# A change to a kernel

A Trainium2 kernel in raw Bass. Each change is traced through the code before it is run; then its result is given, and at the end why.

## The inputs

The reference program's inputs, by name, type and shape:

~~~text
x: float32 [4096, 256]
src: int32 [65536]
dst: int32 [65536]
edge_attr_16: float32 [65536, 16]
edge_weight: float32 [65536]
L0_gnn_vn_emb0: float32 [256]
L0_gnn_We: float32 [5, 16, 256]
L0_gnn_be: float32 [5, 256]
L0_gnn_W1: float32 [5, 256, 512]
L0_gnn_b1: float32 [5, 512]
L0_gnn_W2: float32 [5, 512, 256]
L0_gnn_b2: float32 [5, 256]
L0_gnn_bn_g: float32 [5, 256]
L0_gnn_bn_b: float32 [5, 256]
L0_gnn_bn_m: float32 [5, 256]
L0_gnn_bn_v: float32 [5, 256]
L0_gnn_Wv1: float32 [4, 256, 256]
L0_gnn_bv1: float32 [4, 256]
L0_gnn_vn_g: float32 [4, 256]
L0_gnn_vn_b: float32 [4, 256]
L0_gnn_vn_m: float32 [4, 256]
L0_gnn_vn_v: float32 [4, 256]
L0_gnn_Wv2: float32 [4, 256, 256]
L0_gnn_bv2: float32 [4, 256]
L1_gnn_W_rel: float32 [256, 256]
L1_gnn_b_rel: float32 [256]
L1_gnn_W_root: float32 [256, 256]
L1_gnn_gamma: float32 [256]
L1_gnn_beta: float32 [256]
L2_gnn_W: float32 [256, 256]
L2_gnn_att_src: float32 [8, 32]
L2_gnn_att_dst: float32 [8, 32]
L2_gnn_bias: float32 [256]
L3_gnn_W1: float32 [256, 256]
L3_gnn_b1: float32 [256]
L3_gnn_W2: float32 [256, 256]
L3_gnn_b2: float32 [256]
L3_gnn_W3: float32 [256, 256]
L3_gnn_b3: float32 [256]
~~~

## The kernel

This version passes the check below. Parts that the changes do not touch are left out, as marked.

~~~python
import numpy as np
import concourse.bass as bass
from concourse import mybir
from contextlib import ExitStack
F32 = mybir.dt.float32
I32 = mybir.dt.int32
ALU = mybir.AluOpType
ACT = mybir.ActivationFunctionType
AX = mybir.AxisListType
P = 128
N = 4096
D = 256
# ... lines 13 to 16 left out
HEADS = 8
# ... lines 18 to 28 left out
GW = D + HEADS
AW = D + HEADS + 1
RW = AW + 3
# ... lines 32 to 35 left out
def build(nc, x, src, dst, edge_attr, edge_weight, vn_emb0, We, be, W1, b1, W2, b2, bn_g, bn_b, bn_m, bn_v,
# ... lines 37 to 39 left out
    with ctx:
# ... lines 41 to 51 left out
        H = sb("H", [P, NB * D])
        AGG = sb("AGG", [P, NB * AW])
        Y = sb("Y", [P, NB * D])
# ... lines 55 to 58 left out
        S = sb("S", [P, U, P])
# ... lines 60 to 87 left out
        tab = sb("tab", [P, 2, GW])
# ... lines 89 to 93 left out
        stats = sb("stats", [P, NB, 6])
# ... lines 95 to 154 left out
        f_tab, f_stored = sem("f_tab"), sem("f_stored")
# ... lines 156 to 193 left out
        def copied(o, i):
            return nc.vector.tensor_scalar(o, i, 1.0, None, ALU.mult)
# ... lines 196 to 244 left out
        def edge_pass(kind, k, loads=None, first_work=None, first_dve=None, side=None):
            with nc.Block() as block:
# ... lines 247 to 298 left out
                def _(dve):
                    nc.vector.memset(AGG[:, :], 0.0)
# ... lines 301 to 307 left out
                    def add_sums():
                        b = nc.s_assert_within(dve.snap(last_blk), 0, NB - 1,
                                               skip_runtime_bounds_check_because="a unit's block")
                        a = AGG[:, bass.ds(b * AW, D)]
# ... lines 312 to 332 left out
        def message_pass(l, loads, loads_behind, first_work, w2, own_loads, next_be):
            Hc, Hn = (H, Y) if l % 2 == 0 else (Y, H)
            tmp = shared[:, 8 * D:9 * D]
            def block_of(t, b, pitch=D):
                return t[:, bass.ds(b * pitch, D)]
            def a_block(b):
                return nc.s_assert_within(b, 0, NB - 1, skip_runtime_bounds_check_because="a block of the octet")
            with nc.Block() as block:
# ... lines 341 to 439 left out
                def _(act):
                    nc.scalar.copy(whole(AGG, D, AW), whole(Hc)).then_inc(sums_start, 1)
# ... lines 442 to 456 left out
                    def move(n, b1, b2):
                        act.wait_ge(f_tab, n)
                        if next_be is not None:
                            act.dma_start(tables[(l + 1) % 2][bass.ds(b2 * P, P), :], tab[:, 0, 0:D]
                                          ).then_inc(f_stored, 16)
                        else:
                            act.dma_start(tab[:, 0, 0:D], x[bass.ds(b1 * P, P), :]).then_inc(f_stored, 16)
                    def norm_step(b):
                        if next_be is None:
                            k = act.snap(nn_act)
                            act.wait_ge(n_tab, k)
                            act.dma_start(tables[(l + 1) % 2][bass.ds(b * P, P), :], tab[:, 1, 0:D]
# ... lines 469 to 505 left out
                    else:
# ... lines 507 to 510 left out
                        act.dma_start(tables[(l + 1) % 2][(NB - 1) * P:NB * P, :], tab[:, 1, 0:D]
# ... lines 512 to 519 left out
                def _(dve):
# ... lines 521 to 530 left out
                    def add_sums():
                        a = block_of(AGG, last(), AW)
# ... lines 533 to 536 left out
                    def put_in(n, b):
                        dve.wait_ge(f_turned, n)
                        copied(tin[:, 0, :], block_of(AGG, b, AW)).then_inc(f_in, 1)
                    def normalise(b):
                        k = dve.snap(nn_dve)
                        hn = block_of(Hn, b)
# ... lines 543 to 545 left out
                        nc.vector.tensor_scalar(hn, hn, mv[:, 0, 0:1], rstd[:, 0:1], ALU.subtract, ALU.mult)
                        dve.drain()
                        dve.wait_ge(n_stored, k * 16)
                        copied(tab[:, 1, 0:D], hn).then_inc(n_tab, 1)
                        dve.drain()
                        dve.reg_add(nn_dve, nn_dve, 1)
                    def finish(n, b, before):
                        hn = block_of(Hn, b)
                        if next_be is None:
                            normalise(before)
                        if next_be is not None:
                            nc.vector.scalar_tensor_tensor(hn, tmp, 0.0, block_of(Hc, b), ALU.max, ALU.add)
                            dve.drain()
                            dve.wait_ge(f_stored, n * 16)
                            nc.vector.tensor_tensor(tab[:, 0, 0:D], hn, next_be[:, :], ALU.add).then_inc(f_tab, 1)
                            nc.vector.tensor_tensor(hn, hn, vn[:, :], ALU.add)
                        else:
                            nc.vector.tensor_tensor(hn, tmp, block_of(Hc, b), ALU.add)
                            dve.drain()
                            dve.wait_ge(f_stored, n * 16)
                            nc.vector.tensor_tensor(hn, hn, tab[:, 0, 0:D], ALU.add).then_inc(f_tab, 1)
                            dve.drain()
                            nc.vector.bn_stats(stats[:, 0, :], hn)
                            dve.drain()
                            nc.vector.bn_aggr(mv[:, 0, :], stats[:, 0, :]).then_inc(n_in, 1)
# ... lines 571 to 630 left out
        def conv_pass(n, k, bias, w, loads=None):
            final = n == 2
            def block_of(t, b, pitch=D):
                return t[:, bass.ds(b * pitch, D)]
            def a_block(b):
                return nc.s_assert_within(b, 0, NB - 1, skip_runtime_bounds_check_because="a block of the octet")
            with nc.Block() as block:
# ... lines 638 to 671 left out
                                    if u % 4 == 0:
                                        pe.wait_ge(onehot_ready, c + u + 4)
                                    ins = nc.tensor.matmul(psA[:, 0:D], S[:, u, :], ring[:, q, 0:D],
                                                           start=(u == 0), stop=(u == U - 1))
                                    if u == 0 and first:
                                        ins.then_inc(octet_free, 1)
                                    if u % 4 == 3:
                                        ins.then_inc(onehot_used, 4)
                                pe.reg_add(npe, npe, U)
                            unit(True)
                            with pe.If(cnt > 1):
                                with pe.Fori(1, cnt):
                                    m = pe.snap(nf_pe)
                                    unit(False)
                                    if not final:
                                        turn(m)
                                        result(m)
                                    pe.reg_add(nf_pe, nf_pe, 1)
                    if not final:
                        m = pe.snap(nf_pe)
                        turn(m)
                        result(m)
                        pe.drain()
                        pe.sem_inc(f_turned, 1)
                        pe.sem_inc(f_result, 1)
                    pe.reg_add(nf_pe, nf_pe, 2)
                @block.scalar
                def _(act):
                    nc.scalar.copy(whole(AGG, D, AW), whole(Y)).then_inc(sums_start, 1)
                    act.reg_mov(done_act[0], 0)
                    act.reg_mov(done_act[1], 0)
                    def copy(m):
                        if final:
                            act.wait_ge(f_in, m)
                            nc.scalar.activation(rstd[:, 0:1], mv[:, 0, 1:2],
                                                 ACT.Sqrt, bias=eps[:, 0:1]).then_inc(f_copied, 1)
                        else:
                            act.wait_ge(f_turned, m + 1)
                            nc.scalar.activation(tT[:, 0, :], psT[:, 0:D], ACT.Relu).then_inc(f_copied, 1)
                    def move(m, b):
                        act.wait_ge(f_tab, m)
                        act.dma_start((out if final else tables[(n + 1) % 2])[bass.ds(b * P, P), :], tab[:, 0, 0:D]
                                      ).then_inc(f_stored, 16)
                    with act.Fori(0, NG) as i:
                        for ob in range(OB):
                            lo, cnt = span_of(act, OB * i + ob)
                            next_indices(act, k, i, ob)
                            with act.If(cnt > 1):
                                with act.Fori(1, cnt) as j:
                                    m = act.snap(nf_act)
                                    copy(m)
                                    move(m, a_block(act.snap(done_act[0])))
                                    act.reg_mov(done_act[0], a_block(lo + j - 1))
                                    act.reg_add(nf_act, nf_act, 1)
                    m = act.snap(nf_act)
                    copy(m)
                    move(m, a_block(act.snap(done_act[0])))
                    if not final:
                        act.drain()
                        act.sem_inc(f_copied, 1)
                    move(m + 1, NB - 1)
                    act.reg_add(nf_act, nf_act, 2)
                    act.wait_ge(f_stored, act.snap(nf_act) * 16)
                    act.sem_inc(loads_seen, 1)
                @block.vector
                def _(dve):
                    nc.vector.memset(psA[:, 0:D], 0.0)
                    dve.reg_mov(last_blk, 0)
                    dve.reg_mov(done_dve[0], 0)
                    if final:
                        nc.vector.tensor_tensor(whole(H), whole(H), over(bias), ALU.add)
                    dve.drain()
                    dve.wait_ge(sums_start, L + n + 1)
                    def last():
                        return a_block(dve.snap(last_blk))
                    def dinv_of(b):
                        return dinv[:, bass.ds(b, 1)]
                    def add_sums():
                        a = block_of(AGG, last(), AW)
                        return nc.vector.tensor_tensor(a, a, psA[:, 0:D], ALU.add)
# ... lines 752 to 760 stand in the diff
                            dve.wait_ge(f_turned, m)
                            nc.vector.scalar_tensor_tensor(tin[:, 0, :], a, dinv_of(b), bias, ALU.mult, ALU.add
                                                           ).then_inc(f_in, 1)
                    def finish(m, b):
                        if final:
                            dve.wait_ge(f_copied, m)
# ... lines 767 to 773 stand in the diff
                            dve.wait_ge(f_result, m)
                            nc.vector.tensor_scalar(block_of(Y, b), psO[:, 0:D], dinv_of(b), None, ALU.mult
                                                    ).then_inc(f_used, 1)
                            dve.drain()
                            dve.wait_ge(f_stored, m * 16)
                            copied(tab[:, 0, 0:D], block_of(Y, b)).then_inc(f_tab, 1)
                    with dve.Fori(0, NG) as i:
                        for ob in range(OB):
                            h = OB * i + ob
                            lo, cnt = span_of(dve, h)
                            def unit(blk):
                                c = dve.snap(nd)
                                one_hots(dve, h, blk, c, 0)
                                dve.wait_ge(onehot_used, c + U)
                                dve.wait_ge(unit_added, c + U)
                                add_sums().then_inc(unit_added, U)
                                one_hots(dve, h, blk, c, 1)
                                dve.reg_add(nd, nd, U)
                            unit(lo)
                            dve.reg_mov(last_blk, lo)
                            with dve.If(cnt > 1):
                                with dve.Fori(1, cnt) as j:
                                    m = dve.snap(nf_dve)
                                    b = a_block(lo + j)
                                    unit(b)
                                    dve.drain()
                                    finish(m, a_block(dve.snap(done_dve[0])))
                                    put_in(m, last())
                                    dve.reg_mov(done_dve[0], last_blk)
                                    dve.reg_mov(last_blk, b)
                                    dve.reg_add(nf_dve, nf_dve, 1)
                                    dve.drain()
                    c = dve.snap(nd)
                    m = dve.snap(nf_dve)
                    dve.wait_ge(onehot_used, c + U)
                    dve.wait_ge(unit_added, c + U)
                    add_sums()
                    dve.drain()
                    finish(m, a_block(dve.snap(done_dve[0])))
                    dve.drain()
                    put_in(m, last())
                    finish(m + 1, last())
                    dve.drain()
                    if not final:
                        dve.sem_inc(f_in, 1)
                    dve.reg_add(nf_dve, nf_dve, 2)
        def attention_pass(k, loads):
            W = 3 * 2 * HEADS
            W2 = 2 * HEADS
            PW = 3 * HEADS + 1
            found = small[:, 0:U * W2].rearrange("p (u h) -> p u h", u=U)
            zeros = stk_f[:, 3 * U * P // 2:2 * U * P].bitcast(BF16)[:, 0:U * W]
            turnedS = [psE[:, 512 * g:512 * g + 256].bitcast(BF16) for g in range(2)]
            sT, dT = psE[:, 1024:1024 + P], psE[:, 1024 + P:1024 + 2 * P]
            runT, lastT = psE[:, 1536:1536 + P], psE[:, 1536 + P:1536 + 2 * P]
            GT, DT = GTp[:, P:2 * P], DTp[:, P:2 * P]
            AR = 2 * U
            hot_sets = [flat(t[:, :, :]).bitcast(BF16).rearrange("p (u e) -> p u e", u=U) for t in (tin, tT, tT2)]
            offsets = [small2[:, U * n:U * n + U] for n in range(3)]
            picks_b = scale_row[:, 0:MT * PW // 2].bitcast(BF16).rearrange("p (t w) -> p t w", w=PW)
            rest_f = flat(picks[:, :, :])[:, 0:P].rearrange("p (t h) -> p t h", h=HEADS)
            FLAG = 2.0 ** 126
            shift_now, shift_new, decay = vn[:, :], be_in[:, :], be_row[:, :]
            am, ad = flat(a_max[:, :, :]), flat(a_dst[:, :, :])
            def heads(t):
                return t.rearrange("p (b h) -> p b h", h=HEADS)
            def high(ap):
                halves = ap.bitcast(BF16).rearrange("p (e two) -> p e two", two=2)
                return halves[:, :, 1:2].rearrange("p e o -> p (e o)")
            def sums_bank(eng, c):
                start = nc.s_assert_within((c & U) * (512 // U), 0, 512,
                                           skip_runtime_bounds_check_because="0 or 512")
                return psAT[:, bass.ds(eng.snap(start), AW)]
            def in_range(b):
                return nc.s_assert_within(b, 0, NB - 1, skip_runtime_bounds_check_because="a block of the octet")
            def step_on(i, n):
                if isinstance(i, int):
                    return i + n
                return nc.s_assert_within(i + n, 0, NG - 1, skip_runtime_bounds_check_because="below NG") if n else i
            def ahead(i, ob, by, work):
# ... lines 854 to 865 left out
            with nc.Block() as block:
# ... lines 867 to 910 left out
                def _(pe):
# ... lines 912 to 978 left out
                    def step(i, ob, picking):
                        h = OB * i + ob
                        n = 2 * (i + 1) + ob
                        def sums(c, first, u0, u1):
                            bank = sums_bank(pe, c)
                            for u in range(u0, u1):
# ... lines 985 to 989 left out
                                ins = nc.tensor.matmul(bank, S_att[ob if first else OB][:, u, :],
                                                       ring[:, AR + U * (ob % 2) + u, 0:AW],
# ... lines 992 to 1122 left out
                def _(dve):
# ... lines 1124 to 1127 left out
                    nc.vector.tensor_copy(a_max[:, :, :], whole(AGG, HEADS, AW, D))
                    nc.vector.memset(psT[:, 0:AW], 0.0)
# ... lines 1130 to 1142 left out
                    def scan(n):
# ... lines 1144 to 1147 left out
                        with dve.If(uns > 0):
# ... lines 1149 to 1151 left out
                            with dve.Fori(1, P) as s:
                                nc.vector.tensor_tensor(pen[:, :], DT, DTp[:, bass.ds(P - s, P)], ALU.is_equal)
                                dve.drain()
                                nc.vector.tensor_scalar(pen[:, :], pen[:, :], 1.0, BIG, ALU.subtract, ALU.mult)
# ... lines 1156 to 1162 left out
                                nc.vector.tensor_tensor(last[:, :], last[:, :], pen[:, :], ALU.mult)
                                dve.drain()
                        with dve.Else():
# ... lines 1166 to 1168 left out
                            nc.vector.tensor_scalar(pen[:, :], pen[:, :], -BIG, None, ALU.mult)
# ... lines 1170 to 1172 left out
                        nc.vector.tensor_tensor(run[:, :], run[:, :], last[:, :], ALU.mult).then_inc(runs_ready, 1)
                        number(n + 1)
                    def split_picks(n):
# ... lines 1176 to 1179 left out
                        nc.vector.tensor_scalar(picks_b[:, :, PW - 1:PW],
                                                lastT.rearrange("p (t h) -> p t h", h=HEADS)[:, :, 0:1],
                                                FLAG, None, ALU.mult)
# ... lines 1183 to 1219 left out
                    def new_shift():
                        nc.vector.tensor_tensor(shift_new, am, ad, ALU.add)
                        dve.drain()
                        nc.vector.scalar_tensor_tensor(shift_new, shift_new, 0.2, shift_new, ALU.mult, ALU.max)
# ... lines 1224 to 1229 left out
                    def rescale(i):
# ... lines 1231 to 1235 left out
                        def unit(b, first):
                            f = decay[:, bass.ds(b * HEADS, HEADS)]
                            a = AGG[:, bass.ds(b * AW, D)].rearrange("p (h c) -> p h c", h=HEADS)
                            nc.vector.tensor_tensor(a, a, f.unsqueeze(2).to_broadcast([P, HEADS, C]), ALU.mult)
                            a = AGG[:, bass.ds(b * AW + D, HEADS)]
                            nc.vector.tensor_tensor(a, a, f, ALU.mult)
                        units(dve, lo, count, unit)
                        dve.drain()
                    def add_sums():
# ... lines 1245 to 1247 left out
                        a = AGG[:, bass.ds(in_range(dve.snap(last_blk)) * AW, AW)]
# ... lines 1249 to 1267 left out
                    def exponents(i, ob):
# ... lines 1269 to 1276 left out
                        nc.vector.scalar_tensor_tensor(al[:, :, :], al[:, :, :], 0.2, al[:, :, :],
                                                       ALU.mult, ALU.max)
# ... lines 1279 to 1281 left out
                    def step(i, ob, picking):
# ... lines 1283 to 1285 left out
                        for g in range(2):
                            r = row_slots(ob)[:, 4 * g:4 * g + 4, :]
                            hv = r[:, :, 0:D].rearrange("p u (h c) -> p u h c", h=HEADS)
                            nc.vector.tensor_tensor(
                                hv, hv, r[:, :, D:GW].unsqueeze(3).to_broadcast([P, 4, HEADS, C]),
                                ALU.mult).then_inc(weighed, 4)
# ... lines 1292 to 1326 left out
                    nc.vector.memset(whole(AGG, HEADS, AW, D), 1.0)
                    nc.vector.memset(whole(AGG, 1, AW, GW), 0.0)
                    nc.vector.tensor_tensor(shift_now, am, ad, ALU.add)
                    dve.drain()
                    nc.vector.scalar_tensor_tensor(shift_now, shift_now, 0.2, shift_now, ALU.mult, ALU.max)
# ... lines 1332 to 1482 left out
        with nc.Block() as block:
            @block.sync
            def _(sp):
# ... lines 1486 to 1489 left out
                sp.dma_start(AGG[:, 0:NO * P].rearrange("p (h v) -> p h v", v=P),
# ... lines 1491 to 1521 left out
            def _(act):
# ... lines 1523 to 1525 left out
                for c in range(4):
                    act.dma_start(whole(H)[:, 8 * c:8 * c + 8, :],
                                  x.rearrange("(b p) f -> p b f", p=P)[:, 8 * c:8 * c + 8, :]).then_inc(x_in[c], 16)
            @block.vector
            def _(dve):
# ... lines 1531 to 1539 left out
                nc.vector.memset(ring[:, :, AW - 1:RW], 1.0)
# ... lines 1541 to 1576 left out
        on_vector([
# ... lines 1578 to 1587 left out
            lambda: nc.vector.tensor_scalar(mixed, last_of, -1.0, NB - 1.0, ALU.mult, ALU.add),
            lambda: nc.vector.scalar_tensor_tensor(last_of, mixed, flag, last_of, ALU.mult, ALU.add),
            lambda: nc.vector.scalar_tensor_tensor(mixed, first_of, flag, first_of, ALU.mult, ALU.subtract),
            lambda: nc.vector.tensor_tensor(last_of, last_of, mixed, ALU.add),
            lambda: nc.vector.tensor_scalar_add(last_of, last_of, 1.0),
            lambda: nc.vector.scalar_tensor_tensor(mixed, last_of, float(NB), mixed, ALU.mult, ALU.subtract),
# ... lines 1594 to 1663 left out
        with nc.Block() as block:
# ... lines 1665 to 1670 left out
            def _(dve):
# ... lines 1672 to 1676 left out
                for c in range(4):
                    dve.wait_ge(x_in[c], 16)
                    nc.vector.tensor_tensor(blocks(Y, c), blocks(H, c), over(be_row[:, :], 8), ALU.add
                                            ).then_inc(table_made, 1)
                dve.wait_ge(features_in, 16)
                for hp in range(NO // 2):
                    if hp % 8 == 4:
                        nc.vector.tensor_tensor(blocks(H, hp // 8), blocks(H, hp // 8), over(vn[:, :], 8), ALU.add)
                    ea = AGG[:, 2 * P * hp:2 * P * hp + 2 * P]
# ... lines 1686 to 1733 left out
            def _(sp):
# ... lines 1735 to 1738 left out
                for c in range(4):
                    sp.wait_ge(table_made, c + 1)
                    sp.dma_start(node_view[:, 8 * c:8 * c + 8, :], whole(Y)[:, 8 * c:8 * c + 8, :]
# ... lines 1742 to 1753 left out
        def layer(l, last_layer):
# ... lines 1755 to 1764 left out
            def first_pe(pe):
                if not last_layer:
                    now = H if l % 2 == 0 else Y
# ... lines 1768 to 1792 left out
            def first_dve(dve):
# ... lines 1794 to 1799 left out
                chain(lambda: nc.vector.tensor_copy(ab, we_rep[:, :]),
# ... lines 1801 to 1803 left out
                      lambda: nc.vector.tensor_scalar(a, ab, wpart[:, 0:1], None, ALU.mult),
                      lambda: nc.vector.scalar_tensor_tensor(a, bb, wpart[:, 1:2], a, ALU.mult, ALU.add))
                nc.vector.scalar_tensor_tensor(we_stk[:, :], c, wpart[:, 2:3], a, ALU.mult, ALU.add
                                               ).then_inc(we_split, 1)
                dve.wait_ge(roots, l + 1)
                chain(lambda: nc.vector.reciprocal(rows[:, 0, :], rows[:, 0, :]),
                      lambda: nc.vector.tensor_tensor(scale_row[:, :], rows[:, 0, :], rows[:, 1, :], ALU.mult),
                      lambda: nc.vector.tensor_tensor(bias_row[:, :], rows[:, 4, :], rows[:, 2, :], ALU.subtract),
                      lambda: nc.vector.tensor_tensor(bias_row[:, :], bias_row[:, :], scale_row[:, :], ALU.mult),
                      lambda: nc.vector.tensor_tensor(bias_row[:, :], bias_row[:, :], rows[:, 3, :], ALU.add),
                      lambda: nc.vector.tensor_tensor(w2[:, :, :], w2[:, :, :], over(scale_row[:, :], 4), ALU.mult))
                if last_layer:
                    return
                chain(lambda: nc.vector.reciprocal(vrows[:, 0, :], vrows[:, 0, :]),
                      lambda: nc.vector.tensor_tensor(scale_row[:, :], vrows[:, 0, :], vrows[:, 1, :], ALU.mult),
                      lambda: nc.vector.tensor_tensor(vrows[:, 2, :], vrows[:, 4, :], vrows[:, 2, :], ALU.subtract),
                      lambda: nc.vector.tensor_tensor(vrows[:, 2, :], vrows[:, 2, :], scale_row[:, :], ALU.mult),
# ... lines 1821 to 1824 left out
                nc.vector.tensor_scalar(vtT, psT[:, 0:D], 1.0, None, ALU.mult).then_inc(vn_dve, 1)
                dve.wait_ge(vn_pe, VPE * l + 3)
                chain(lambda: nc.vector.tensor_tensor(vtin, psO[:, 0:D], scale_row[:, :], ALU.mult),
# ... lines 1828 to 1830 left out
                nc.vector.tensor_scalar(vtT, psT[:, 0:D], 1.0, None, ALU.mult).then_inc(vn_dve, 1)
# ... lines 1832 to 1839 left out
        def block_stats(b):
            return nc.vector.bn_stats(flat(stats[:, :, :])[:, bass.ds(b * 6, 6)] if not isinstance(b, int)
                                      else stats[:, b, :], blk(AGG, b, D, AW))
# ... lines 1843 to 1851 left out
        def layer_norm(store=None, t=AGG, pitch=AW):
# ... lines 1853 to 1855 left out
            with nc.Block() as block:
                @block.vector
                def _(dve):
                    for b in range(NB):
                        ins = nc.vector.bn_aggr(mv[:, b, :], stats[:, b, :])
# ... lines 1861 to 1864 left out
                    nc.vector.scalar_tensor_tensor(shift[:, :], mv[:, :, 0:1].rearrange("p b o -> p (b o)"), -1.0,
                                                   rstd[:, :], ALU.mult, ALU.mult)
                    dve.drain().then_inc(norm_ready, 1)
                    for b in range(0, NB, 2):
                        nc.vector.tensor_scalar(H[:, D * b:D * b + D], t[:, pitch * b:pitch * b + D],
                                                mv[:, b, 0:1], rstd[:, b:b + 1], ALU.subtract, ALU.mult
                                                ).then_inc(norm_done, 1)
                @block.scalar
                def _(act):
# ... lines 1874 to 1877 left out
                    for b in range(1, NB, 2):
                        nc.scalar.activation(H[:, D * b:D * b + D], t[:, pitch * b:pitch * b + D], ACT.Identity,
# ... lines 1880 to 1882 left out
                def _(sp):
                    if store:
                        for c in range(4):
# ... lines 1886 to 1888 left out
                            sp.dma_start(store[:, b:b + NB // 4, :], whole(H)[:, b:b + NB // 4, :]
# ... lines 1890 to 1917 left out
        H, Y = Y, H
# ... lines 1919 to 1957 left out
        def root_start(act):
            for t in (root_copied, root_done, root_used):
                act.sem_inc(t, 1)
            nc.scalar.copy(flat(tin[:, :, :]), H[:, 0:2 * D]).then_inc(root_in, 1)
# ... lines 1962 to 1979 left out
        def root_act(act, i, ob):
# ... lines 1981 to 1984 left out
            if ob == 3:
                nc.scalar.copy(flat(tin[:, :, :]), pair(H, i + 1)).then_inc(root_in, 1)
        def root_dve(dve, i, ob):
            if ob == 3:
                dve.wait_ge(root_done, i + 2)
                nc.vector.tensor_tensor(pair(Y, i).rearrange("p (b f) -> p b f", f=D),
# ... lines 1991 to 1995 left out
        def pre_second(dve, b, q):
            return copied(tin[:, q, :], blk(AGG, b, D, AW))
        def to_agg(dve, b, q):
            return nc.vector.tensor_tensor(blk(AGG, b, D, AW), result_of(q), blk(Y, b), ALU.add)
        node_phase(0, pre_second, to_agg, sum_rows=lambda b: blk(AGG, b, D, AW))
# ... lines 2001 to 2003 left out
        def sums(b0, b1):
            return rows_of(AGG, b0, b1, AW)
        on_vector([lambda: nc.vector.tensor_scalar(scale_row[:, :], psA[:, 0:D], 1.0 / N, None, ALU.mult)])
# ... lines 2007 to 2009 left out
        with nc.Block() as block:
            @block.vector
            def _(dve):
# ... lines 2013 to 2016 left out
                for r, scores in ((0, D), (1, D + HEADS)):
                    nc.vector.tensor_tensor(prod, hT[:, :, 0:D], att_rows[:, r:r + 1, :].to_broadcast([P, 2, D]),
                                            ALU.mult)
# ... lines 2020 to 2030 left out
            def _(act):
                for g in range(NB // GRP):
# ... lines 2033 to 2036 left out
                    nc.scalar.activation(rows_of(Y, GRP * g, GRP * g + GRP), sums(GRP * g, GRP * g + GRP), ACT.Square
                                         ).then_inc(squared, 1)
            @block.tensor
            def _(pe):
                for b in range(NB):
                    if b % GRP == 0:
                        pe.wait_ge(squared, b // GRP + 1)
                    nc.tensor.matmul(psV[:, 0:D], ones[:, :], Y[:, D * b:D * b + D],
# ... lines 2045 to 2047 left out
        on_vector([lambda: nc.vector.reciprocal(scale_row[:, :], scale_row[:, :]),
                   lambda: nc.vector.tensor_tensor(scale_row[:, :], scale_row[:, :], rows[:, 0, :], ALU.mult)])
        def relu(e, b0, b1):
            return e.tensor_scalar(sums(b0, b1), sums(b0, b1), 0.0, None, ALU.max)
        def add_h(e, b0, b1):
            return e.tensor_tensor(sums(b0, b1), sums(b0, b1), rows_of(H, b0, b1), ALU.add)
        def relu_add(e, b0, b1):
            if e is nc.vector:
                return e.scalar_tensor_tensor(sums(b0, b1), sums(b0, b1), 0.0, rows_of(H, b0, b1), ALU.max, ALU.add)
# ... lines 2057 to 2059 left out
        on_both(lambda e, b0, b1: e.tensor_tensor(sums(b0, b1), sums(b0, b1), over(scale_row[:, :], b1 - b0),
                                                  ALU.mult),
# ... lines 2062 to 2064 left out
        def pre_h(dve, b, q):
            return copied(tin[:, q, :], blk(H, b))
        def post_att(dve, b, q):
            r = result_of(q, GW + HEADS)
            nc.vector.tensor_copy(blk(flat(a_dst[:, :, :]), b, HEADS, HEADS), r[:, GW:GW + HEADS])
            return copied(blk(AGG, b, GW, AW), r[:, 0:GW])
        def store_att(sp, b, q):
            t = att_table[bass.ds(b * P, P), :] if not isinstance(b, int) else att_table[b * P:b * P + P, :]
            return sp.dma_start(t, blk(AGG, b, GW, AW))
# ... lines 2074 to 2078 left out
        den, count = whole(AGG, HEADS, AW, D), whole(AGG, 1, AW, GW)
# ... lines 2080 to 2084 left out
        def weigh_rows(e, b0, b1):
            r = sums(b0, b1).rearrange("p b (h c) -> p b h c", h=HEADS)
            return e.tensor_tensor(r, r, inverse[:, b0:b1, :].unsqueeze(3).to_broadcast([P, b1 - b0, HEADS, C]),
                                   ALU.mult)
# ... lines 2089 to 2096 left out
        def post_conv(dve, b, q):
            return nc.vector.tensor_scalar(blk(Y, b), result_of(q), dv(b), None, ALU.mult)
        def table_conv(pool, b, q):
            return nc.gpsimd.tensor_copy(tab[:, q, 0:D], blk(Y, b))
        def store_conv(sp, b, q):
            return sp.dma_start(node_rows(b), tab[:, q, 0:D])
# ... lines 2103 to 2126 left out
~~~

## The check

Each version is built for the chip and then run in the instruction-level simulator with its race detector on. The run must end, and the outputs must be finite and agree with the reference within bounds. A version can fail by a data race, a semaphore race, a deadlock, NaN or inf, wrong values, a read of memory that it has not written, or a refusal by the build. The simulator fills memory that was never written with NaN and refuses most reads of bytes that still belong to an earlier tile.

## Change 1, to the kernel above

~~~diff
--- before.py
+++ after.py
@@ -752,9 +752,11 @@
                     def put_in(m, b):
                         a = block_of(AGG, b, AW)
                         if final:
-                            nc.vector.scalar_tensor_tensor(a, a, dinv_of(b), block_of(H, b), ALU.mult, ALU.add)
+                            y = block_of(Y, b)
                             dve.drain()
-                            nc.vector.bn_stats(stats[:, 0, :], a)
+                            nc.vector.scalar_tensor_tensor(y, a, dinv_of(b), block_of(H, b), ALU.mult, ALU.add)
+                            dve.drain()
+                            nc.vector.bn_stats(stats[:, 0, :], y)
                             dve.drain()
                             nc.vector.bn_aggr(mv[:, 0, :], stats[:, 0, :]).then_inc(f_in, 1)
                         else:
@@ -767,7 +769,7 @@
                             nc.vector.reciprocal(rstd[:, 0:1], rstd[:, 0:1])
                             dve.drain()
                             dve.wait_ge(f_stored, m * 16)
-                            nc.vector.tensor_scalar(tab[:, 0, 0:D], block_of(AGG, b, AW),
+                            nc.vector.tensor_scalar(tab[:, 0, 0:D], block_of(Y, b),
                                                     mv[:, 0, 0:1], rstd[:, 0:1],
                                                     ALU.subtract, ALU.mult).then_inc(f_tab, 1)
                         else:
~~~

### Trace

1. Hunk one, `put_in` with `final` set: a view `y = block_of(Y, b)` is named, a drain is added before `scalar_tensor_tensor`, its output moves from `a` (AGG) to `y`, and `bn_stats` reads `y`. Hunk two, `finish` with `final` set: `tensor_scalar` into `tab[:, 0, 0:D]` reads `block_of(Y, b)` instead of `block_of(AGG, b, AW)`. Buffers: Y, AGG, H, stats, tab. No semaphore, bank or loop bound is altered.

2. Shapes and addresses. Y is `[P, NB * D]`, and `block_of(t, b, pitch=D)` gives columns b·256 to b·256+255. For b = 0 that is 0..255, for b = 16 it is 4096..4351, and for b = 31 it is 7936..8191, the end of Y with N/P = 32 blocks. The reader in hunk two uses the same default pitch, so writer and reader name the same bytes. AGG keeps pitch AW where it is read. The register b already indexes H at pitch D in the old line.

3. Operand rules. `scalar_tensor_tensor` now takes `a` and H from SBUF with `dinv_of(b)` as a [P,1] scalar and writes Y in SBUF. All of them span 128 partitions from partition 0, so the two-input quadrant hazard on VectorE does not arise. The output no longer overlaps an input, which is the easier case.

4. Who else reads Y in this pass? ACT begins with `nc.scalar.copy(whole(AGG, D, AW), whole(Y)).then_inc(sums_start, 1)`. Could DVE overwrite Y block 0 while ACT still reads it? DVE runs `dve.wait_ge(sums_start, L + n + 1)` before its loop; with n = 2 that is L + 3. Each message pass and each conv pass shows one such increment, so the third conv copy supplies L + 3. The increment rides on the copy and fires at its completion, so the ACT read is finished first. The printed ACT stores and PE operands of the final pass use `tab`, S, ring and psA, not Y.

5. Is Y written before `finish` reads it? First trip in the first octet with cnt > 1: `done_dve[0]` is 0, so `finish(m, 0)` is a filler call and reads Y block 0. Pass n = 1 wrote that block through `tensor_scalar(block_of(Y, b), psO[:, 0:D], ...)`, so the data are finite and old. The filler row goes to out block 0, and the real row follows later: `done_act[0]` becomes lo + j - 1, which is 0 for lo = 0 and j = 1, so the second move rewrites it. The order between those two stores is unchanged, since DVE waits `f_stored` at m·16 before refilling tab and ACT waits on f_tab before the next move.

6. First trip, write after read: `finish` reads Y block 0, then `put_in(m, last())` with last = 0 writes Y block 0. Does anything part them? The Trainium skill says same-engine order needs more than the per-op flush when data depend. The added `dve.drain()` stands directly between the two, so this closes.

7. Read after write on AGG. `unit(b)` calls `add_sums()` on block `last()`; the following `dve.drain()` precedes `finish`, and a further drain precedes the fused op. At the tail, `add_sums(); dve.drain()` does the same.

8. Middle trip, say last = 6, b = 7, done = 5. `finish(m, 5)` reads Y block 5, written one trip earlier, with the drain after the write, the one before `bn_stats`' successor, and the trip-ending drain between. Then `put_in` writes block 6, drains, `bn_stats` reads block 6, drains, and `bn_aggr` writes mv and increments f_in. The previous `tensor_scalar` that read mv and rstd is drained before this, so ACT's next rstd write after f_in cannot catch it.

9. Last trips. `finish(m, done)`, drain, `put_in(m, 31)`, `finish(m + 1, 31)`. There is no drain between the last two calls, but Y block 31 is followed by two drains inside `put_in`, and mv reaches `finish` only after `wait_ge(f_copied, m + 1)`, which follows ACT's wait on f_in, plus the drain after the reciprocal.

10. Does a lost write matter? AGG no longer holds dinv·a + H. Its only printed reader in the final pass was the line that hunk two moves. No other use after that pass is printed; lines 2103 to 2126 are left out. Counts for f_in, f_copied, f_tab and f_stored stay as they were, so nothing new can wait for ever.

11. Weighing: arithmetic is the same values placed in Y. The riskiest new access is the write of Y against ACT's whole-Y copy, closed by `dve.wait_ge(sums_start, L + n + 1)`; next is the block 0 filler read, closed by the added drain. The forecast is a pass, with the remaining doubt in unprinted users of Y.

Verdict before the run: it passes the check (chance of passing: 94 in 100).

### Result

The version passed the check.

## Why change 1 passed

A near version failed with a data race:

~~~text
RaceCondition: Single-core race (core 0)
WRITE(H) without proper synchronization with prior op READ(H) which is DVE instruction #8752, but this WRITE is only synchronized with DVE instructions through #8751.
Prior Instruction I-28073 : DVE TensorScalarPtr out=[dt.float32@tab_set:[[528, 128], [1, 256]]] in=[dt.float32@H_set:R[DVE_tmp_28078][[8192, 128], [1, 256]], dt.float32@mv_set:[[64, 128], [1, 1]], dt.float32@rstd_set:[[32, 128], [1, 1]]] op0=AluOpType.subtract reverse0=False op1=AluOpType.mult reverse1=False apply_transpose=False is_tensor_scalar_addr=False is_scalar_tensor_tensor=False is_tensor_tensor_scan=False negate_second_output=False  update:S[f_tab]++1
[cut]
~~~

From that version to this one:

~~~diff
--- before.py
+++ after.py
@@ -754,4 +754,5 @@
                         if final:
                             y = block_of(Y, b)
+                            dve.drain()
                             nc.vector.scalar_tensor_tensor(y, a, dinv_of(b), block_of(H, b), ALU.mult, ALU.add)
                             dve.drain()
~~~

The place most easily broken is inside DVE's loop: `finish(m, a_block(dve.snap(done_dve[0])))` reads `block_of(Y, b)` into `tab`, and `put_in(m, last())` follows with no drain between the two calls. `put_in` now writes Y. The `dve.drain()` after `y = block_of(Y, b)` parts them, and it is the only line that the near version lacks.

The near run's message shows what it prevents. The prior read is DVE I-28073, a TensorScalarPtr with output `tab_set`, inputs `H_set`, `mv_set` and `rstd_set`, and `update:S[f_tab]++1`: the `tensor_scalar` of `finish`. The buffer is called H because `H, Y = Y, H` stands earlier. The cut message does not print the writer; likely it is the `scalar_tensor_tensor` into `y`. DVE was synchronized only through #8751, while the read is #8752.

The trip is not named. Likely it is the first filler trip: `done_dve[0]` starts at 0, and if `lo` is 0 both calls touch block 0. At the tail a `dve.drain()` already stood between the calls.

The rule comes from the message: this write after a same-engine read needed synchronization. The skill page on VectorE measures stale reads after writes, not this direction. The older kernel had the same call order on AGG, written in place; no printed line shows why the checker accepted that.

The trace in hindsight. The forecast was right. Step 6 decided it: the read, the write to block 0 and the added drain.

Step 6 overstates its support in "same-engine order needs more than the per-op flush when data depend": the page's measurement covers a read after a write, and this pair is a write after a read. The message supplies the rule here.

Step 10 is false in "Its only printed reader in the final pass was the line that hunk two moves": the old `bn_stats(stats[:, 0, :], a)` read that result too, and it now reads `y`.

Step 11 ranks ACT's whole-Y copy first; the near run failed at the pair it ranks second. Step 10 leaned on left-out lines for later users of AGG, and step 11 kept a doubt about unprinted users of Y; for the checker the pass settles both. Chip behaviour: not run.

To carry over. When a result is moved from an in-place update to another buffer that the preceding instruction on the same engine reads, check for a drain between that read and the new write, above all on the filler trip where both indices can be the same block.
